# A change to a kernel

A Trainium2 kernel in Tile. Each change is traced through the code before it is run; then its result is given, and at the end why.

## The inputs

From the reference program:

~~~python
kernel_name = 'mk_recurrent_d2_jaxref_r4_2f8faf'
~~~

The reference program's inputs, by name, type and shape:

~~~text
L0_attn_x: float32 [2, 2048, 256]
L0_attn_qkv_w: float32 [256, 768]
L0_attn_qkv_b: float32 [768]
L0_attn_rq_w: float32 [256, 64]
L0_attn_rq_b: float32 [64]
L0_attn_rkv_w: float32 [256, 128]
L0_attn_rkv_b: float32 [128]
L0_attn_rout_w: float32 [64, 256]
L0_attn_rout_b: float32 [256]
L0_attn_out_w: float32 [256, 256]
L0_attn_out_b: float32 [256]
L0_attn_gl_w: float32 [16, 1]
L0_attn_gr_w: float32 [16, 1]
L0_ffn_Wr: float32 [8, 256]
L0_ffn_W1: float32 [8, 256, 1024]
L0_ffn_b1: float32 [8, 1024]
L0_ffn_Wo: float32 [1024, 256]
L0_ffn_bo: float32 [256]
L0_ffn_gamma: float32 [256]
L0_ffn_beta: float32 [256]
L1_attn_ln1_g: float32 [256]
L1_attn_ln1_b: float32 [256]
L1_attn_w_qkv: float32 [256, 768]
L1_attn_b_qkv: float32 [768]
L1_attn_w_out: float32 [256, 256]
L1_attn_b_out: float32 [256]
L1_attn_ln2_g: float32 [256]
L1_attn_ln2_b: float32 [256]
L1_attn_w1: float32 [256, 1024]
L1_attn_b1: float32 [1024]
L1_attn_w2: float32 [1024, 256]
L1_attn_b2: float32 [256]
L1_ffn_wqkv: float32 [2, 256, 1536]
L1_ffn_q_scale: float32 [2, 64]
L1_ffn_k_scale: float32 [2, 64]
L1_ffn_wo: float32 [2, 512, 256]
L1_ffn_ln_g: float32 [2, 256]
L1_ffn_ln_b: float32 [2, 256]
L1_ffn_w1: float32 [2, 256, 1364]
L1_ffn_b1: float32 [2, 1364]
L1_ffn_w2: float32 [2, 682, 256]
L1_ffn_b2: float32 [2, 256]
~~~

## The kernel

This version passes the check below. Parts that the changes do not touch are left out, as marked.

~~~python
from contextlib import ExitStack
import concourse.bass as bass
import concourse.tile as tile
from concourse import mybir
from concourse._compat import with_exitstack
F32 = mybir.dt.float32
AF = mybir.ActivationFunctionType
ALU = mybir.AluOpType
AX = mybir.AxisListType
P = 128
B, S, D = 2, 2048, 256
NT = B * S // P
TPB = S // P
GT = 4
GW = GT * P
NG = NT // GT
GPB = NG // B
E, FF = 8, 1024
I32 = mybir.dt.int32
FT = NT + E - 1
DH, INNER, HID = 64, 512, 682
HC = 6
BIG = 1e30
CAP = 1e29
@with_exitstack
def kernel_body(ctx: ExitStack, tc: tile.TileContext, io: dict, col: dict):
# ... lines 27 to 29 left out
    def sb(pool, shape, tag, bufs=None):
        kw = {} if bufs is None else {"bufs": bufs}
        return pool.tile(list(shape), F32, name=tag, tag=tag, **kw)
    const = ctx.enter_context(tc.tile_pool(name="const", bufs=1, side="left"))
    ps = ctx.enter_context(tc.tile_pool(name="ps", bufs=2, space=PS))
    def bank(tag):
        return ps.tile([P, 512], F32, name=tag, tag=tag, bufs=4 if tag == "s" else 2)
    cst = sb(const, [P, io["cst"].shape[1]], "cst")
    nc.sync.dma_start(cst, io["cst"])
    ident = cst[:, 0:128]
    mask_c, mask_d = cst[:, 128:256], cst[:, 256:448]
    cols = sb(const, io["cols"].shape, "cols")
    nc.sync.dma_start(cols, io["cols"])
    nhalf = sb(const, [P, 16], "nhalf")
    nc.vector.memset(nhalf, -0.5)
    def cc(name, i=0, p=P):
        return cols[0:p, col[name] + i : col[name] + i + 1]
# ... lines 47 to 51 left out
    ati = const.tile([P, NT], I32, name="ati", tag="ati")
    def copy(i, out, in_):
        if i % 2:
            nc.scalar.copy(out, in_)
        else:
            nc.vector.tensor_copy(out, in_)
    def bc(ap, axis, shape):
        return ap.unsqueeze(axis).to_broadcast(list(shape))
    def ln_moments(pool, mv, i, pieces):
        st = sb(pool, [P, 2, 6], "ln_st", 2)
        for j, piece in enumerate(pieces):
            nc.vector.bn_stats(st[:, j, :], piece)
        nc.vector.bn_aggr(mv[:, i, :], st[:, 0 : len(pieces), :].rearrange("p a b -> p (a b)"))
    def ln_rsqrt(rs, mv, eps):
        n = mv.shape[1]
        nc.gpsimd.tensor_scalar(rs, mv[:, :, 1], eps, 1.0, ALU.add, ALU.mult)
        nc.gpsimd.tensor_tensor(rs, rs, nhalf[:, 0:n], ALU.pow)
    def normalize(out, in_, mv, rs, i):
        nc.vector.tensor_scalar(out, in_, mv[:, i, 0:1], rs[:, i : i + 1], ALU.subtract, ALU.mult)
    def in_turn(*lanes):
        order = []
        for i, (a, b, lane) in enumerate(lanes):
            total, at = sum(w for w, _ in lane), 0.0
            for w, do in lane:
                order.append((a + (b - a) * (at + w / 2) / total, i, len(order), do))
                at += w
        for _, _, _, do in sorted(order, key=lambda x: x[:3]):
# ... lines 79 to 89 stand in the diff
                    rhs=kT[32 * s : 32 * s + 32, v, k0 : k0 + 64 * nk],
# ... lines 91 to 100 stand in the diff
                    sc[:, 192 * v : 192 * v + 64 * nk].rearrange("p (k j) -> p k j", j=64),
                    mask[:, mask.shape[1] - 64 * nk :].rearrange("p (k j) -> p k j", j=64),
                    mn[:, v : v + 1],
                )
            for v in range(2):
                w = pr[:, :, v, :]
                nc.scalar.activation(
                    w, w, AF.Exp, bias=mn[:, v : v + 1], scale=-1.0, accum_out=zs[:, v, blk, s : s + 1]
                )
            prs.append(pr)
        return prs
    copies = [0]
    def turned(pool, prs):
        pts = []
        for pr in prs:
            nk = pr.shape[1]
            tp = bank("tp")
            for k in range(nk):
                nc.tensor.transpose(
                    tp[:, k * P : (k + 1) * P], pr[:, k, :, :].rearrange("p v j -> p (v j)"), ident
                )
            pt = sb(pool, [P, nk, P], "pt", 4)
            copies[0] += 1
# ... lines 124 to 133 stand in the diff
                        rhs=pt[64 * v : 64 * v + 64, k, :],
                        start=(k == 0),
                        stop=(k == nk - 1),
                    )
    def sums():
        return [bank("acc").rearrange("p (b q) -> p b q", q=P) for _ in range(2)]
    def sums_out(pool, acc):
        aT = sb(pool, [P, 2, 2, P], "aT", 2)
        for v in range(2):
            copy(v, aT[:, v, :, :], acc[v][:, 0:2, :])
        return aT
    def divided(pool, aT, rz):
        tp = bank("tp").rearrange("p (v b n) -> p v b n", v=2, b=2)
# ... lines 147 to 150 left out
        for e in range(2):
            h = slice(64 * e, 64 * e + 64)
            nc.vector.tensor_tensor(
# ... lines 154 to 156 left out
                ALU.mult,
            )
        return o
    def project_q(hT, w, q, bq, c):
        mm = bank("s")
        for k in range(2):
            nc.tensor.matmul(mm, lhsT=w[:, k, c * P : (c + 1) * P], rhs=hT[:, k, :], start=(k == 0), stop=(k == 1))
        m3 = mm.rearrange("p (b q) -> p b q", q=64)
        be, bo = bq
        nc.scalar.activation(q[:, c, :, 0, :], m3, AF.Identity, bias=be[:, c : c + 1], scale=cc("even"))
        nc.vector.tensor_scalar(q[:, c, :, 1, :], m3, cc("odd"), bo[:, c : c + 1], ALU.mult, ALU.add)
    def project_k(hT, w, kT, bk, c):
        mm = bank("s")
# ... lines 170 to 173 left out
        if c:
            nc.scalar.activation(kT[:, c, P:], mm, AF.Identity, bias=cc(bk, c))
# ... lines 176 to 178 left out
        mm = bank("s")[:, 0 : 2 * P].rearrange("p (b n) -> p b n", b=2)
# ... lines 180 to 193 left out
        be = sb(pool, [P, 2], "bqe", 1)
        bo = sb(pool, [P, 2], "bqo", 1)
        b = cols[:, col[name] : col[name] + 2]
        nc.vector.tensor_scalar(be, b, cc("even"), None, ALU.mult)
        nc.vector.tensor_scalar(bo, b, cc("odd"), None, ALU.mult)
# ... lines 199 to 207 left out
        mm = bank("s")[:, 0:D]
# ... lines 209 to 224 left out
    wq = ctx.enter_context(tc.tile_pool(name="wq", bufs=1, side="left"))
    ph = ctx.enter_context(tc.tile_pool(name="ph", bufs=1, side="left"))
# ... lines 227 to 233 left out
        wqkv_d[l] = sb(wq, [P, 2, 3 * INNER], "d_wqkv")
# ... lines 235 to 246 left out
        xs, h = shifted_rows(pool, what, r), x[:, :, P:D]
# ... lines 248 to 255 left out
    def gate_head(r):
        x = G[:, group(r), :]
        lane = []
        if r < NG:
# ... lines 260 to 264 left out
                d["sg"] = sb(ph, [P, GT, D], "sg", 1)
# ... lines 266 to 273 left out
                nc.gpsimd.tensor_tensor(d["sg"][:, t, :], d["sg"][:, t, :], d["yg"][:, t, :], ALU.mult)
                nc.vector.tensor_tensor(x[:, t, :], x[:, t, :], d["sg"][:, t, :], ALU.add)
                ln_moments(ph, d["mv"], t, [x[:, t, :]])
            lane.append((0.1, fetch))
            lane += [(0.3, lambda t=t: gather(t)) for t in range(GT)]
            lane.append((3, lambda: None))
            lane.append((1, lambda: nc.scalar.activation(d["yg"], d["yg"], AF.Silu)))
            lane += [(1, lambda t=t: residual(t)) for t in range(GT)]
            lane.append((0.1, lambda: nc.sync.dma_start(rows_r[:, group(r), :], x)))
            lane.append((1, lambda: ln_rsqrt(d["rs"], d["mv"], 1e-5)))
            lane.append((2, lambda: None))
            for t in range(GT):
                lane.append((1, lambda t=t: normalize(x[:, t, :], x[:, t, :], d["mv"], d["rs"], t)))
        lane.append((0.1, lambda: shift(ph, "xs_a", r, x)))
        def turn(c):
            if r not in heads:
                heads[r] = sb(ph, [P, 2, GW], "hT", 2)
            tp = bank("tp")
            for t in range(GT):
                nc.tensor.transpose(
                    tp[:, t * P : (t + 1) * P], shifted["xs_a", r][:, t, :] if c else x[:, t, 0:P], ident
                )
            copy(c, heads[r][:, c, :], tp)
        return lane + [(1, lambda: turn(0)), (2, lambda: None), (1, lambda: turn(1))]
    with ExitStack() as l0_ctx, tc.manual_schedule(engines=ordered):
        def pool(name, bufs, side, ctx=l0_ctx):
            return ctx.enter_context(tc.tile_pool(name=name, bufs=bufs, side=side))
        dram = l0_ctx.enter_context(tc.tile_pool(name="dram", bufs=1, space=bass.MemoryType.DRAM))
        wa, pa, l0 = pool("wa", 1, "left"), pool("pa", 2, "left"), pool("l0", 1, "right")
        oh = sb(l0, [P, NT, E], "oh")
# ... lines 304 to 307 left out
        xn = sb(xp, [P, NT, D], "xn")
        for g in range(NG):
            nc.sync.dma_start(xn[:, g * GT : (g + 1) * GT, :], xin[:, g * GT : (g + 1) * GT, :])
            if g == 0:
                wr = sb(l0, [P, 2, E], "wr")
                nc.sync.dma_start(wr, io["WrT"].rearrange("(k p) e -> p k e", p=P))
                wqkv = sb(wa, [P, 2, 3 * D], "wqkv")
                nc.sync.dma_start(wqkv, io["L0_attn_qkv_w"].rearrange("(k p) n -> p k n", p=P))
                rqw = sb(wa, [P, 2, 64], "rqw")
                nc.sync.dma_start(rqw, io["L0_attn_rq_w"].rearrange("(k p) n -> p k n", p=P))
                rkvw = sb(wa, [P, 2, 128], "rkvw")
# ... lines 319 to 326 stand in the diff
        cst_a = sb(wa, [P, io["cst_a"].shape[1]], "cst_a")
        nc.sync.dma_start(cst_a, io["cst_a"])
        mask_a = cst_a[:, 0:192], cst_a[:, 192:384]
        mask_lat = cst_a[:, 384:512]
        desc = cst_a[:, 512:520]
        before = cst_a[:, 520:648]
        starts = cst_a[:, 648 : 648 + NT]
        places = cst_a[:, 648 + NT : 648 + NT + FT]
        bout, gl, gr = rows[:, 0:256], rows[:, 256:272], rows[:, 272:288]
        bv, brout, brv = halves[:, 0:128], halves[:, 128:256], halves[:, 256:288]
        zero = sb(wa, [P, D], "zero")
# ... lines 338 to 346 stand in the diff
            xT = xT_of(g)
            o = oh[:, g * GT : (g + 1) * GT, :]
            def moments(t):
                if not t:
                    d["mv"] = sb(xp, [P, GT, 2], "ln_mv", 3)
                    d["rs"] = sb(xp, [P, GT], "ln_rs", 3)
                ln_moments(xp, d["mv"], t, [xg[:, t, :]])
            def turn(c):
                tp = bank("tp")
                for t in range(GT):
                    nc.tensor.transpose(tp[:, t * P : (t + 1) * P], xg[:, t, c * P : (c + 1) * P], ident)
                copy(c, xT[:, c, :], tp)
            def logits():
                lg = d["lg"] = bank("s")[:, 0 : GT * E].rearrange("p (t e) -> p t e", t=GT)
                for t in range(GT):
                    for k in range(2):
                        nc.tensor.matmul(
                            lg[:, t, :],
                            lhsT=xT[:, k, t * P : (t + 1) * P],
# ... lines 366 to 372 left out
                nc.vector.tensor_tensor(o, o, bc(desc, 1, [P, GT, E]), ALU.mult)
# ... lines 374 to 378 left out
            lane += [(1, lambda c=c: turn(c)) for c in range(2)] + [(1, lambda: None), (1, logits)]
            return lane
        def route():
# ... lines 382 to 389 left out
                d["total"] = sb(xp, [P, NT, E], "total")
# ... lines 391 to 396 left out
                nc.vector.tensor_copy(cum[0], d["total"])
# ... lines 398 to 412 left out
                tiles = sb(xp, [P, E], "tiles")
# ... lines 414 to 423 left out
            def places_of():
# ... lines 425 to 427 left out
                nc.vector.tensor_tensor(row, row, bc(d["first"], 1, [P, NT, E]), ALU.add)
                nc.vector.tensor_tensor(row, row, oh, ALU.mult)
                at = sb(xp, [P, NT], "at")
# ... lines 431 to 444 left out
        pm, late = [], {}
        sorted_tiles = {}
        def open_experts():
            x_ctx.close()
            pm.append(pool("pm", 1, "right"))
            Wo = sb(pm[0], [P, FF // P, D], "Wo")
            nc.sync.dma_start(Wo, io["L0_ffn_Wo"].rearrange("(c p) n -> p c n", p=P))
            rows_b = load_rows(pm[0], "rows_b")
            late.update(Wo=Wo, **{n: rows_b[:, 256 * i : 256 * (i + 1)] for i, n in enumerate(("bo", "gamma", "beta"))})
        def expert_load(i):
            e = nc.sync.value_load(exi[0:1, i : i + 1], min_val=0, max_val=E - 1)
            d = sorted_tiles[i] = {}
            d["w"] = sb(pm[0], [P, 2 * FF + FF // P], "w1", 2)
            nc.sync.dma_start(d["w"], io["W1b"][bass.ds(e, 1), :, :].rearrange("o p n -> p (o n)"))
            d["xs"] = sb(pm[0], [P, D], "xs", 3)
            nc.sync.dma_start(d["xs"], xsort[i * P : (i + 1) * P, :])
        def expert(i):
            d = {}
            def begin():
                if i + 1 < FT:
                    expert_load(i + 1)
                d.update(sorted_tiles.pop(i))
                tp = bank("tp")
                for k in range(2):
                    nc.tensor.transpose(tp[:, k * P : (k + 1) * P], d["xs"][:, k * P : (k + 1) * P], ident)
# ... lines 470 to 472 left out
                nc.gpsimd.tensor_tensor(d["y"], d["xs"], late["bo"], ALU.add)
            def first():
                w = d["w"]
                it = d["it"] = sb(pm[0], [P, FF // P, P], "it", 2)
                for half in range(2):
                    mm = bank("s")
                    for c in range(4):
                        ic = 4 * half + c
                        for k in range(2):
                            nc.tensor.matmul(
                                mm[:, c * P : (c + 1) * P],
                                lhsT=w[:, k * FF + ic * P : k * FF + (ic + 1) * P],
                                rhs=d["xsT"][:, k, :],
                                start=(k == 0),
                                stop=(k == 1),
                            )
                    for c in range(4):
                        ic = 4 * half + c
                        nc.scalar.activation(
                            it[:, ic, :], mm[:, c * P : (c + 1) * P], AF.Gelu, bias=w[:, 2 * FF + ic : 2 * FF + ic + 1]
                        )
            def second(half):
                if not half:
                    d["mm"] = bank("s")
                mm, n = d["mm"], FF // P // 2
                for ic in range(n * half, n * half + n):
                    nc.tensor.matmul(
                        mm[:, 0:D], lhsT=d["it"][:, ic, :], rhs=late["Wo"][:, ic, :], start=(ic == 0), stop=(ic == 2 * n - 1)
                    )
                if half:
                    y = d["y"]
                    nc.vector.tensor_tensor(y, mm[:, 0:D], y, ALU.add)
                    mv = d["mv"] = sb(pm[0], [P, 1, 2], "e_mv", 3)
                    rs = d["rs"] = sb(pm[0], [P, 1], "e_rs", 3)
                    ln_moments(pm[0], mv, 0, [y])
                    ln_rsqrt(rs, mv, 1e-12)
            def end():
                y = d["y"]
                normalize(y, y, d["mv"], d["rs"], 0)
                nc.gpsimd.tensor_tensor(y, y, late["gamma"], ALU.mult)
                nc.gpsimd.tensor_tensor(y, y, late["beta"], ALU.add)
                nc.sync.dma_start(ysort[i * P : (i + 1) * P, :], y)
            return begin, first, lambda: second(0), lambda: second(1), end
# ... lines 516 to 529 left out
            return lane
        groups, values, zss, accs, scores, turns, outs = {}, {}, {}, {}, {}, {}, {}
        def head(g):
            d = groups[g] = {}
            gi = g % GPB
            nl = 16 * gi
            xT = xT_of(g)
# ... lines 537 to 545 stand in the diff
                    nc.gpsimd.tensor_copy(d["pooled"], groups[g - 1]["pooled"])
                    nc.gpsimd.tensor_copy(d["rk"], groups[g - 1]["rk"])
                else:
                    nc.gpsimd.memset(d["pooled"], 0.0)
                    nc.gpsimd.memset(d["rk"], 0.0)
            def pool_tokens():
                nc.vector.tensor_reduce(
# ... lines 553 to 578 stand in the diff
                    for k in range(2):
                        nc.tensor.matmul(
                            mm[64 * v : 64 * v + 64, 0:32],
                            lhsT=pooled[:, k, :],
                            rhs=rkvw[:, k, 64 + 32 * v : 96 + 32 * v],
                            start=(k == 0),
                            stop=(k == 1),
                        )
                nc.vector.scalar_tensor_tensor(d["rv"], mm[:, 0:32], 1.0 / 32, brv, ALU.mult, ALU.add)
            lane = [(0.5, begin), (0.5, pool_tokens)]
            lane += [(1, lambda c=c: project_q(xT, wqkv, d["q"], (bqe, bqo), c)) for c in range(2)]
            lane += [(1, lambda c=c: project_k(xT, wqkv, d["kT"], "a_bk", c)) for c in range(2)]
            return lane + [(1, latent_queries), (1, latent_keys)]
# ... lines 592 to 619 stand in the diff
                    )
            scores["latent", n] = pr, zl
        def scale_latent(n):
            pr, zl = scores["latent", n]
            nc.vector.tensor_scalar(zl, zl, 1e-30, None, ALU.max)
            nc.vector.reciprocal(zl, zl)
            nc.vector.tensor_tensor(pr, pr, bc(zl, 3, [P, 2, 2, 64]), ALU.mult)
        def turn_latent(n):
            pr, _ = scores.pop(("latent", n))
            tp = bank("tp")
            for blk in range(2):
                nc.tensor.transpose(
                    tp[:, blk * P : (blk + 1) * P], pr[:, blk, :, :].rearrange("p v j -> p (v j)"), ident
                )
            pt = turns["latent", n] = sb(pa, [P, 2, P], "ptl", 2)
            nc.scalar.copy(pt.rearrange("p k q -> p (k q)"), tp[:, 0 : 2 * P])
        def total_latent(n):
            accs[n] = sums()
            pt, rv = turns.pop(("latent", n)), groups[n // GT]["rv"]
            for v in range(2):
                nc.tensor.matmul(
                    accs[n][v][32 * v : 32 * v + 32, 2:4, :].rearrange("p b q -> p (b q)"),
                    lhsT=rv[64 * v : 64 * v + 64, :],
                    rhs=pt[64 * v : 64 * v + 64, :, :].rearrange("p b q -> p (b q)"),
                    start=True,
# ... lines 645 to 682 stand in the diff
                    mm[:, 0 : 2 * P].rearrange("p (b n) -> p b n", b=2),
                    bc(brout, 1, [P, 2, P]),
                    ALU.add,
                )
                d["g2"] = sb(pa, [P, 16, 16], "g2")
                nc.gpsimd.tensor_tensor(d["g2"], rem, bc(gr, 1, [P, 16, 16]), ALU.mult)
            return take, spread
        def finish(n):
            d = outs[n]
            def take():
                acc = accs.pop(n)
                d["aT"] = sums_out(pa, acc)
                zs = zss[n]
                nc.vector.tensor_scalar(zs, zs, 1e-30, None, ALU.max)
                nc.vector.reciprocal(zs, zs)
            def divide():
                d["o"] = divided(pa, d["aT"], zss.pop(n))
            lo = lambda: d["o"].rearrange("p b v s d -> p (b v s) d")
            def weigh():
                d["g1"] = sb(pa, [P, 16, 16], "g1")
                nc.gpsimd.tensor_tensor(d["g1"], lo(), bc(gl, 1, [P, 16, 16]), ALU.mult)
                nc.gpsimd.tensor_tensor(d["g1"], d["g1"], d["g2"], ALU.add)
                nc.gpsimd.tensor_tensor(lo(), lo(), d["rem"], ALU.subtract)
            def gate():
                d["gate"] = sb(pa, [P, 16], "gate")
                nc.vector.tensor_reduce(d["gate"], d["g1"], AX.X, ALU.add)
                nc.scalar.activation(d["gate"], d["gate"], AF.Exp, scale=-1.0)
            def mix():
                nc.vector.tensor_scalar(d["gate"], d["gate"], 1.0, None, ALU.add)
                nc.vector.reciprocal(d["gate"], d["gate"])
                nc.vector.tensor_tensor(lo(), lo(), bc(d["gate"], 2, [P, 16, 16]), ALU.mult)
                nc.gpsimd.tensor_tensor(lo(), lo(), d["rem"], ALU.add)
            def back():
                d["oT"] = turned_out(pa, d["o"].rearrange("p b v s d -> p b (v s d)"))
            def out():
                s = sb(pa, [P, D], "s")
                nc.vector.tensor_tensor(s, times_out(d["oT"], outw), bout, ALU.add)
                nc.sync.dma_start(rows_s[:, n, :], s)
                del outs[n]
            return [take, divide, weigh, gate, mix, back, out]
        def attention(g):
            lane = []
            none = lambda: None
# ... lines 726 to 750 stand in the diff
        turn_latent(0)
        flow = experts()
        shares = [0, 0, 0.36, 1, 1, 1, 1, 0.7]
        weight = sum(w for w, _ in flow) / sum(shares)
        sends = [(1, lambda t=t: send(t)) for t in range(NT)]
        for g in range(NG):
            lanes = [(0, 1, attention(g))]
            if g < NG - 1:
                lanes.append((0.05, 0.75, head(g + 1)))
# ... lines 760 to 764 left out
            if g == 2:
                lanes.append((0, 0.56, sends[11:]))
                lanes.append((0.57, 0.62, [(1, open_experts)] + [(1, lambda: expert_load(0))]))
            share, due = [], weight * shares[g]
            while flow and (due > 0 or g == NG - 1):
                due -= flow[0][0]
                share.append(flow.pop(0))
            if share:
                lanes.append((1 - shares[g] if g == 2 else 0, shares[g] if g == NG - 1 else 1, share))
            if g == NG - 2:
                lanes.append((0.5, 1, [(1, lambda: load_wqkv(0))]))
            if g == NG - 1:
                (_, fetch), *rest = gate_head(0)
                lanes += [(0.3, 0.4, [(1, fetch)]), (0.77, 1, rest)]
            in_turn(*lanes)
        for step in finish(NT - 1):
            step()
    wd = ctx.enter_context(tc.tile_pool(name="wd", bufs=1, side="left"))
    with tc.tile_pool(name="pd", bufs=2, side="left") as pd, tc.manual_schedule(engines=ordered):
        NR, NM = 2 * NG, 2 * NT
        wo, w1, w2 = {}, {}, {}
        def load_wo(l):
            wo[l] = sb(wd, [P, INNER // P, D], "d_wo")
            nc.sync.dma_start(wo[l], io["d_wo"][l].rearrange("(k p) n -> p k n", p=P))
        def load_w1(l):
            w1[l] = sb(wd, [P, 2, 2 * HC - 1, P], "d_w1")
            nc.sync.dma_start(
                w1[l].rearrange("p k c n -> p k (c n)"), io["d_w1"][l].rearrange("(k p) n -> p k n", p=P)
# ... lines 793 to 812 left out
        def weigh64(qT, kT, blk, nk):
            banks = [bank("s") for _ in range(2)]
# ... lines 815 to 825 left out
            prs = []
            for sc in banks:
                pr = sb(pd, [P, nk, 2, 64], "pr", 4)
                mn = sb(pd, [P, 2], "mn", 6)
# ... lines 830 to 853 left out
        x1s, tiles, scores, turns, accs, outs = {}, {}, {}, {}, {}, {}
# ... lines 855 to 873 left out
        def prepare(m):
# ... lines 875 to 891 left out
            def values():
# ... lines 893 to 934 left out
            def scale():
# ... lines 936 to 951 left out
        def score(i):
            n, blk = i // 2, i % 2
            scores[i] = weigh64(tiles[n]["0T"], tiles[n]["1T"], blk, min(3, i % (2 * TPB) + 1))
        def turn_weights(i):
            turns[i] = turned(pd, scores.pop(i))
        def sum_block(i):
# ... lines 958 to 962 left out
            keys = [(m, b) for m in (n - 1, n) for b in range(2)][blk : blk + 3][3 - min(3, i % (2 * TPB) + 1) :]
            collect64(turns.pop(i), accs[n], blk, [tiles[m]["v"][:, b, :, :] for m, b in keys])
        def divide(n):
            acc = accs.pop(n)
# ... lines 967 to 1010 left out
        def attention(r):
            lane = []
            for i in range(2 * GT * r, 2 * GT * (r + 1)):
                n, odd = i // 2 - 1, i % 2
                def turn(i=i, n=n, odd=odd):
                    turn_weights(i)
                    if n >= 0 and not odd:
                        divide(n)
                def small(i=i):
                    if i + 1 < 2 * NM:
                        score(i + 1)
                    sum_block(i)
# ... lines 1023 to 1028 left out
        def forward(r, t0=0, nt=GT):
# ... lines 1030 to 1045 left out
            def turn(c):
                tp = bank("tp")
                for i, t in enumerate(ts):
                    nc.tensor.transpose(
                        tp[:, i * P : (i + 1) * P], shifted["xs_b", r][:, t, :] if c else d["h2"][:, t, :], ident
                    )
                out = d["h2T"][:, c, 0:w]
                if c:
                    nc.scalar.activation(out, tp[:, 0:w], AF.Identity, bias=cc(f"d_lb{l}", c), scale=cc(f"d_lg{l}", c))
                else:
                    nc.vector.tensor_scalar(out, tp[:, 0:w], cc(f"d_lg{l}", c), cc(f"d_lb{l}", c), ALU.mult, ALU.add)
            def widen(cs):
# ... lines 1058 to 1067 left out
                for c in cs:
                    ge = sb(pd, [P, GW], "ge")[:, 0:w]
                    if c < HC - 1:
                        gate, linear, n = columns(2 * c), columns(2 * c + 1), P
                    else:
                        both, n = columns(2 * c), 64
                        gate, linear = both[64:P], both[0:64]
# ... lines 1075 to 1111 left out
        for r in range(NR):
            lanes.append((r, r + 1, attention(r)))
            ahead = [prepare(m) for m in range(GT * r + 2, min(GT * r + GT + 2, NM))]
# ... lines 1115 to 1128 left out
    cw_qkv = sb(wq, [P, 2, 3 * D], "d_wqkv")
# ... lines 1130 to 1132 left out
    w1 = sb(wd, [P, 2, 4 * D], "d_w1")
# ... lines 1134 to 1136 left out
    with tc.tile_pool(name="pc", bufs=2, side="left") as pc, tc.manual_schedule(engines=ordered):
# ... lines 1138 to 1144 left out
        groups, values, zss, accs, scores, turns, outs = {}, {}, {}, {}, {}, {}, {}
        def head(g):
# ... lines 1147 to 1169 left out
            def turn(c):
                if not c:
                    d["hT"] = sb(ph, [P, 2, GW], "hT", 2)
                tp = bank("tp")
                for t in range(GT):
                    nc.tensor.transpose(tp[:, t * P : (t + 1) * P], d["h"][:, t, c * P : (c + 1) * P], ident)
                affine(d["hT"][:, c, :], tp, c, "c_ln1_g", "c_ln1_b")
            def keys(c):
                if not c:
                    d["kT"] = sb(pc, [P, 2, P + GW], "kT")
                    if gi:
                        nc.gpsimd.tensor_copy(d["kT"][:, :, 64:P], groups[g - 1]["kT"][:, :, GW + 64 :])
# ... lines 1182 to 1200 left out
        def project_values(n):
            values[n] = project_v(pc, groups[n // GT]["hT"], cw_qkv, bv, n % GT)
        def score(i):
            n, strips = i // 2, ((0, 1), (2, 3))[i % 2]
            if i % 2 == 0:
                zss[n] = sb(pc, [P, 2, 2, 4], "zs", 3)
            g, zs = groups[n // GT], zss[n]
            banks = [bank("s").rearrange("p (b v n) -> p b v n", b=2, v=2) for _ in strips]
            for blk in range(2):
                bi = 2 * (n % GT) + blk
                for v in range(2):
                    for sc, st in zip(banks, strips):
                        h = slice(32 * st, 32 * st + 32)
                        nc.tensor.matmul(
                            sc[:, blk, v, :],
                            lhsT=g["q"][h, v, bi, :, :].rearrange("p e q -> p (e q)"),
                            rhs=g["kT"][h, v, 64 + 64 * bi : 192 + 64 * bi],
                            start=True,
                            stop=True,
                        )
            scores[i] = []
            for sc, st in zip(banks, strips):
                pr = sb(pc, [P, 4, 2, 64], "pr", 4)
                mn = sb(pc, [P, 2, 2], "mn", 6)
                parts = [(blk, v, pr[:, 2 * blk : 2 * blk + 2, v, :]) for blk in range(2) for v in range(2)]
                for blk, v, w in parts:
                    soften(
                        w,
                        sc[:, blk, v, :].rearrange("p (k j) -> p k j", j=64),
                        mask_c.rearrange("p (k j) -> p k j", j=64),
                        mn[:, blk, v : v + 1],
                    )
                for blk, v, w in parts:
                    nc.scalar.activation(
                        w, w, AF.Exp, bias=mn[:, blk, v : v + 1], scale=-1.0, accum_out=zs[:, v, blk, st : st + 1]
                    )
                scores[i].append(pr)
        def total(i):
            n, strips = i // 2, ((0, 1), (2, 3))[i % 2]
            if i % 2 == 0:
                accs[n] = sums()
            acc, pts = accs[n], turns.pop(i)
            before_v = values[n - 1] if n % TPB else zero_v
            vs = [(before_v, 1), (values[n], 0), (values[n], 1)]
            for blk in range(2):
                for k in range(2):
                    vt, h = vs[blk + k]
                    for v in range(2):
                        for pt, st in zip(pts, strips):
                            nc.tensor.matmul(
                                acc[v][32 * st : 32 * st + 32, blk, :],
                                lhsT=vt[64 * v : 64 * v + 64, h, 32 * st : 32 * st + 32],
                                rhs=pt[64 * v : 64 * v + 64, 2 * blk + k, :],
                                start=(k == 0),
                                stop=(k == 1),
                            )
        def finish(n):
            d = {}
            g, t = n // GT, n % GT
            def take():
                nc.vector.reciprocal(zss[n], zss[n])
                d["aT"] = sums_out(pc, accs.pop(n))
            def divide():
                d["o"] = divided(pc, d["aT"], zss.pop(n))
            def back():
# ... lines 1266 to 1273 left out
        def attention(g):
            lane = []
            none = lambda: None
            for n in range(GT * g, GT * (g + 1)):
                take, divide, back, out = finish(n - 1) if n else [none] * 4
                ahead = (lambda n=n: project_values(n + 1)) if n + 1 < NT else none
                for i, among in ((2 * n, (take, divide, back)), (2 * n + 1, (out, ahead, none))):
                    def turn(i=i):
                        turns[i] = turned(pc, scores.pop(i))
# ... lines 1283 to 1287 left out
        def forward(g, t0=0, nt=GT):
# ... lines 1289 to 1302 left out
            def turn(c):
                if not c:
                    d["h2T"] = sb(pc, [P, 2, GW], "h2T", 1)
                tp = bank("tp")
                for i, t in enumerate(ts):
                    nc.tensor.transpose(tp[:, i * P : (i + 1) * P], d["h2"][:, t, c * P : (c + 1) * P], ident)
                affine(d["h2T"][:, c, 0:w], tp[:, 0:w], c, "c_ln2_g", "c_ln2_b")
# ... lines 1310 to 1356 left out
def _constants():
# ... lines 1358 to 1361 left out
    mask_a = [np.where((j3 >= np.maximum(r, low)) & (j3 < r + 128), 0.0, BIG) for low in (1, 0)]
    mask_c = np.where(j <= r + 64, 0.0, BIG)
    mask_d = np.where((j3 >= r) & (j3 <= r + 128), 0.0, BIG)
    mask_lat = np.where(j - 64 < r // 32, 0.0, BIG)
# ... lines 1366 to 1371 left out
    half = np.arange(0, DH, 2, dtype=f)
# ... lines 1373 to 1375 left out
    base = (half + f(0.4 * DH)) / f(1.4 * DH)
    power = (t - f(S // 2)) / f(64.0)
    scale = base[None, :] ** power[:, None]
    cos, sin = np.cos(freqs), np.sin(freqs)
    rot = np.stack([f(-8.0) * cos * scale, cos / scale, f(-8.0) * sin * scale, sin / scale], 1).astype(f)
    return cst, cst_a, np.ascontiguousarray(rot)
# ... lines 1382 to 1386 left out
def _layout(a):
    import numpy as np
    d = {n: a[n] for n in _DIRECT}
    d["WrT"] = a["L0_ffn_Wr"].T
    w1 = a["L0_ffn_W1"].reshape(E, 2, P, FF).transpose(0, 2, 1, 3).reshape(E, P, 2 * FF)
    b1 = a["L0_ffn_b1"].reshape(E, FF // P, P).transpose(0, 2, 1)
    d["W1b"] = np.concatenate([w1, b1], 2)
    d["cst"], d["cst_a"], d["rot"] = _constants()
    w1 = np.zeros((2, D, 2 * HC - 1, P), np.float32)
    lin, gate = (a["L1_ffn_w1"][..., HID * h : HID * (h + 1)] for h in range(2))
    full = HC - 1
    w1[:, :, 0 : 2 * full : 2] = gate[..., : full * P].reshape(2, D, full, P)
    w1[:, :, 1 : 2 * full : 2] = lin[..., : full * P].reshape(2, D, full, P)
    w1[:, :, 2 * full, : HID - full * P] = lin[..., full * P :]
    w1[:, :, 2 * full, 64 : 64 + HID - full * P] = gate[..., full * P :]
    d["d_w1"] = w1.reshape(2, D, (2 * HC - 1) * P)
    w2 = np.zeros((2, HC * P, D), np.float32)
    w2[:, :HID] = a["L1_ffn_w2"]
    d["d_w2"] = w2
    d["d_wo"] = a["L1_ffn_wo"].reshape(2, 2, 2, 2, DH, D).transpose(0, 3, 2, 1, 4, 5).reshape(2, INNER, D)
    col, parts = {}, []
    def add(name, v):
        v = np.asarray(v, np.float32).reshape(-1)
        n = -(-v.size // P)
        c = np.zeros(n * P, np.float32)
        c[: v.size] = v
        col[name] = sum(p.shape[1] for p in parts)
        parts.append(c.reshape(n, P).T)
    odd = (np.arange(P) % 32) // 16
    add("even", np.where(odd == 0, -0.25, 0.0))
# ... lines 1417 to 1424 stand in the diff
    add("c_bk", a["L1_attn_b_qkv"][D : 2 * D])
    for l in range(2):
        add(f"d_lg{l}", a["L1_ffn_ln_g"][l])
        add(f"d_lb{l}", a["L1_ffn_ln_b"][l])
        add(f"d_b1a{l}", a["L1_ffn_b1"][l, :HID])
        add(f"d_b1g{l}", a["L1_ffn_b1"][l, HID:])
    d["cols"] = np.concatenate(parts, 1)
    def row(*vs):
        return np.concatenate([np.asarray(v).reshape(-1) for v in vs])[None, :]
    def even_odd(m):
# ... lines 1435 to 1445 stand in the diff
            a["L0_attn_qkv_b"][2 * D :].reshape(2, P),
            even_odd(a["L0_attn_rout_b"]).reshape(2, P),
            a["L0_attn_rkv_b"][64:].reshape(2, 32),
        ],
        1,
    )
    d["halves_c"] = a["L1_attn_b_qkv"][2 * D :].reshape(2, P)
    d["rows_b"] = row(a["L0_ffn_bo"], a["L0_ffn_gamma"], a["L0_ffn_beta"])
    d["rows_c"] = row(a["L1_attn_b_out"], a["L1_attn_b2"])
    d["rows_d"] = np.concatenate(
        [row(a["L1_ffn_b2"][l], a["L1_ffn_q_scale"][l], a["L1_ffn_k_scale"][l]) for l in range(2)]
    )
    return {n: np.ascontiguousarray(v) for n, v in d.items()}, col
def kernel(**inputs):
    import numpy as np
    import concourse.bacc as bacc
    from concourse.bass_utils import run_bass_kernel_spmd
    arrays, col = _layout({n: np.asarray(v) for n, v in inputs.items()})
    nc = bacc.Bacc("TRN2", target_bir_lowering=False, num_devices=1)
    io = {
        n: nc.dram_tensor(f"in_{n}_dram", v.shape, mybir.dt.from_np(v.dtype), kind="ExternalInput").ap()
        for n, v in arrays.items()
    }
    io["out"] = nc.dram_tensor("out_dram", (B, S, D), F32, kind="ExternalOutput").ap()
    with tile.TileContext(nc) as tc:
        kernel_body(tc, io, col)
    r = run_bass_kernel_spmd(nc, [{f"in_{n}_dram": v for n, v in arrays.items()}], core_ids=[0])
    return r.results[0]["out_dram"]
~~~

## The check

Each version is built for the chip and then run in the instruction-level simulator with its race detector on. The run must end, and the outputs must be finite and agree with the reference within bounds. A version can fail by a data race, a semaphore race, a deadlock, NaN or inf, wrong values, a read of memory that it has not written, or a refusal by the build. The simulator fills memory that was never written with NaN and refuses most reads of bytes that still belong to an earlier tile. Tile gives a tile its slot at its first write; tiles of one tag take their slots in the order in which the code first writes them, while other ready work may be reordered; a deadlock over slots is found when the kernel is built.

## Change 1, to the kernel above

~~~diff
--- before.py
+++ after.py
@@ -79,11 +79,11 @@
             do()
     def soften(pr, sc, mask, mn):
         nc.vector.tensor_tensor_reduce(pr, sc, mask, 1.0, CAP, ALU.add, ALU.min, mn)
-    def weigh16(pool, q, kT, bi, nk, mask, strips, zs, blk):
-        banks = [bank("s") for _ in strips]
+    def weigh16(pool, q, kT, bi, nk, mask, zs, blk, more=None):
+        banks = [bank("s") for _ in range(4)]
         k0 = P + 64 * (bi - nk + 1)
         for v in range(2):
-            for sc, s in zip(banks, strips):
+            for s, sc in enumerate(banks):
                 nc.tensor.matmul(
                     sc[:, 192 * v : 192 * v + 64 * nk],
                     lhsT=q[32 * s : 32 * s + 32, v, bi, :, :].rearrange("p e q -> p (e q)"),
@@ -91,10 +91,12 @@
                     start=True,
                     stop=True,
                 )
+        if more is not None:
+            more([sc[:, 384:448] for sc in banks])
         prs = []
-        for sc, s in zip(banks, strips):
+        for s, sc in enumerate(banks):
             pr = sb(pool, [P, nk, 2, 64], "pr", 4)
-            mn = sb(pool, [P, 2], "mn", 6)
+            mn = sb(pool, [P, 2], "mn", 8)
             for v in range(2):
                 soften(
                     pr[:, :, v, :],
@@ -124,10 +126,10 @@
             copy(copies[0], pt.rearrange("p k q -> p (k q)"), tp[:, 0 : nk * P])
             pts.append(pt)
         return pts
-    def collect16(pts, strips, acc, blk, nk, vs):
+    def collect16(pts, acc, blk, nk, vs):
         for k in range(nk):
             for v in range(2):
-                for pt, s in zip(pts, strips):
+                for s, pt in enumerate(pts):
                     nc.tensor.matmul(
                         acc[v][32 * s : 32 * s + 32, blk, :],
                         lhsT=vs[k][64 * v : 64 * v + 64, 32 * s : 32 * s + 32],
@@ -319,8 +321,8 @@
                 nc.sync.dma_start(rkvw, io["L0_attn_rkv_w"].rearrange("(k p) n -> p k n", p=P))
                 halves = load_halves(wa, "halves_a")
             if g == 1:
-                routw = sb(wa, [64, 2, 2, P], "routw")
-                nc.sync.dma_start(routw, io["a_rout_w"].rearrange("p (a b n) -> p a b n", a=2, b=2))
+                routw = sb(wa, [64, 2, P], "routw")
+                nc.sync.dma_start(routw, io["a_rout_w"].rearrange("p (e n) -> p e n", e=2))
                 outw = sb(wa, [P, 2, D], "outw")
                 nc.sync.dma_start(outw, io["a_out_w"].rearrange("(k p) n -> p k n", p=P))
                 rows = load_rows(wa, "rows_a")
@@ -338,9 +340,9 @@
         nc.vector.memset(zero, 0.0)
         nc.sync.dma_start(xsort.rearrange("(n p) d -> p n d", p=P), bc(zero, 1, [P, FT, D]))
         bqe, bqo = masked_biases(wa, "a_bq")
-        brq = sb(wa, [64, 2], "brq")
-        nc.vector.tensor_scalar(brq[:, 0:1], cc("a_brq", p=64), cc("even", p=64), None, ALU.mult)
-        nc.vector.tensor_scalar(brq[:, 1:2], cc("a_brq", p=64), cc("odd", p=64), None, ALU.mult)
+        brq = sb(wa, [P, 2], "brq")
+        nc.vector.tensor_scalar(brq[:, 0:1], cc("a_brq"), cc("even"), None, ALU.mult)
+        nc.vector.tensor_scalar(brq[:, 1:2], cc("a_brq"), cc("odd"), None, ALU.mult)
         def prep(g):
             d = {}
             xg = xn[:, g * GT : (g + 1) * GT, :]
@@ -537,9 +539,9 @@
             def begin():
                 d["q"] = sb(pa, [P, 2, 2 * GT, 2, 64], "q")
                 d["kT"] = sb(pa, [P, 2, P + GW], "kT")
-                d["rq"] = sb(pa, [64, 2 * GT, 2, 64], "rq")
+                d["rq"] = sb(pa, [P, GT, 2, 64], "rq")
                 d["pooled"] = sb(pa, [P, 2, 64], "pooled")
-                d["rk"] = sb(pa, [64, 64], "rk")
+                d["rk"] = sb(pa, [P, 64], "rk")
                 d["rv"] = sb(pa, [P, 32], "rv")
                 if gi:
                     nc.gpsimd.tensor_copy(d["kT"][:, :, 0:P], groups[g - 1]["kT"][:, :, GW:])
@@ -553,26 +555,33 @@
                     d["pooled"][:, :, nl : nl + 16], xT.rearrange("p k (l w) -> p k l w", w=32), AX.X, ALU.add
                 )
             def latent_queries():
-                mm = bank("s")
+                mm = bank("s")[:, 0 : GW // 2].rearrange("p (t q) -> p t q", q=64)
                 for k in range(2):
-                    nc.tensor.matmul(mm[0:64, :], lhsT=rqw[:, k, :], rhs=xT[:, k, :], start=(k == 0), stop=(k == 1))
-                m3 = mm[0:64, :].rearrange("p (b q) -> p b q", q=64)
+                    for blk in range(2):
+                        nc.tensor.matmul(
+                            mm[64 * blk : 64 * blk + 64],
+                            lhsT=rqw[:, k, :],
+                            rhs=xT[:, k, :].rearrange("p (t b q) -> p b t q", b=2, q=64)[:, blk],
+                            start=(k == 0),
+                            stop=(k == 1),
+                        )
                 rq = d["rq"]
-                nc.scalar.activation(rq[:, :, 0, :], m3, AF.Identity, bias=brq[:, 0:1], scale=cc("even", p=64))
-                nc.vector.tensor_scalar(rq[:, :, 1, :], m3, cc("odd", p=64), brq[:, 1:2], ALU.mult, ALU.add)
+                nc.scalar.activation(rq[:, :, 0, :], mm, AF.Identity, bias=brq[:, 0:1], scale=cc("even"))
+                nc.vector.tensor_scalar(rq[:, :, 1, :], mm, cc("odd"), brq[:, 1:2], ALU.mult, ALU.add)
             def latent_keys():
                 mm = bank("s")
                 pooled = d["pooled"]
                 for k in range(2):
-                    nc.tensor.matmul(
-                        mm[0:64, 0:16],
-                        lhsT=rkvw[:, k, 0:64],
-                        rhs=pooled[:, k, nl : nl + 16],
-                        start=(k == 0),
-                        stop=(k == 1),
-                    )
+                    for h in range(2):
+                        nc.tensor.matmul(
+                            mm[64 * h : 64 * h + 64, 0:16],
+                            lhsT=rkvw[:, k, 0:64],
+                            rhs=pooled[:, k, nl : nl + 16],
+                            start=(k == 0),
+                            stop=(k == 1),
+                        )
                 nc.scalar.activation(
-                    d["rk"][:, nl : nl + 16], mm[0:64, 0:16], AF.Identity, bias=cc("a_brk", p=64), scale=1.0 / 32
+                    d["rk"][:, nl : nl + 16], mm[:, 0:16], AF.Identity, bias=cc("a_brk"), scale=1.0 / 32
                 )
                 mm = bank("s")
                 for v in range(2):
@@ -592,28 +601,29 @@
         def project_values(n):
             g, t = n // GT, n % GT
             values[n] = project_v(pa, xT_of(g), wqkv, bv, t)
-        def weigh_latent(n):
+        def score_latent(n, banks):
             g, t = n // GT, n % GT
             rq, rk = groups[g]["rq"], groups[g]["rk"]
-            banks = [bank("s")[:, 0:P].rearrange("p (b l) -> p b l", b=2) for _ in range(2)]
-            for blk in range(2):
-                for v in range(2):
-                    nc.tensor.matmul(
-                        banks[v][:, blk, :],
-                        lhsT=rq[32 * v : 32 * v + 32, 2 * t + blk, :, :].rearrange("p e q -> p (e q)"),
-                        rhs=rk[32 * v : 32 * v + 32, :],
-                        start=True,
-                        stop=True,
-                    )
+            for s, sc in enumerate(banks):
+                nc.tensor.matmul(
+                    sc,
+                    lhsT=rq[32 * s : 32 * s + 32, t, :, :].rearrange("p e q -> p (e q)"),
+                    rhs=rk[32 * s : 32 * s + 32, :],
+                    start=True,
+                    stop=True,
+                )
+            scores["latent", n] = banks
+        def weigh_latent(n):
+            banks = scores["latent", n]
             pr = sb(pa, [P, 2, 2, 64], "prl", 2)
             mn = sb(pa, [P, 2, 2], "mnl", 2)
             zl = sb(pa, [P, 2, 2], "zl", 2)
-            for v in range(2):
-                for blk in range(2):
+            for blk in range(2):
+                for v in range(2):
                     at = 64 - 2 * (2 * (n % TPB) + blk)
-                    soften(pr[:, blk, v, :], banks[v][:, blk, :], mask_lat[:, at : at + 64], mn[:, blk, v : v + 1])
-            for v in range(2):
-                for blk in range(2):
+                    soften(pr[:, blk, v, :], banks[2 * blk + v], mask_lat[:, at : at + 64], mn[:, blk, v : v + 1])
+            for blk in range(2):
+                for v in range(2):
                     w = pr[:, blk, v, :]
                     nc.scalar.activation(
                         w, w, AF.Exp, bias=mn[:, blk, v : v + 1], scale=-1.0, accum_out=zl[:, blk, v : v + 1]
@@ -645,38 +655,47 @@
                     stop=True,
                 )
         def split(i):
-            n, j = divmod(i, 4)
-            return n, j // 2, ((0, 1), (2, 3))[j % 2], min(3, 2 * (n % TPB) + j // 2 + 1)
+            n, blk = divmod(i, 2)
+            return n, blk, min(3, 2 * (n % TPB) + blk + 1)
         def score(i):
-            n, blk, strips, nk = split(i)
-            if i % 4 == 0:
+            n, blk, nk = split(i)
+            if not blk:
                 zss[n] = sb(pa, [P, 2, 2, 4], "zs", 3)
             d = groups[n // GT]
-            scores[i] = weigh16(pa, d["q"], d["kT"], 2 * (n % GT) + blk, nk, mask_a[blk], strips, zss[n], blk)
-        def turn(i):
-            turns[i] = turned(pa, scores.pop(i))
+            more = (lambda banks: score_latent(n + 1, banks)) if blk and n + 1 < NT else None
+            scores[i] = weigh16(pa, d["q"], d["kT"], 2 * (n % GT) + blk, nk, mask_a[blk], zss[n], blk, more)
+            if more is not None:
+                weigh_latent(n + 1)
+        def turn(i, half):
+            prs = scores[i][2 * half : 2 * half + 2]
+            turns[i] = turns.get(i, []) + turned(pa, prs)
         def total(i):
-            n, blk, strips, nk = split(i)
+            n, blk, nk = split(i)
             keys = [(m, h) for m in (n - 1, n) for h in range(2)][blk : blk + 3][3 - nk :]
-            collect16(turns.pop(i), strips, accs[n], blk, nk, [values[m][:, h, :] for m, h in keys])
+            del scores[i]
+            collect16(turns.pop(i), accs[n], blk, nk, [values[m][:, h, :] for m, h in keys])
         def latent_out(n):
             d = outs[n] = {}
             def take():
-                d["latT"] = sb(pa, [64, 2, P], "latT")
+                d["latT"] = sb(pa, [64, 2, 64], "latT")
                 for v in range(2):
-                    copy(v, d["latT"][32 * v : 32 * v + 32], accs[n][v][32 * v : 32 * v + 32, 2:4, :])
+                    h = slice(32 * v, 32 * v + 32)
+                    lat = d["latT"][h]
+                    acc = accs[n][v][h, 2:4, :].rearrange("p b (e q) -> p b e q", e=2)
+                    first, second = (cols[h, col[name] : col[name] + 1] for name in ("first", "second"))
+                    nc.scalar.activation(lat, acc[:, :, 0, :], AF.Copy, scale=first)
+                    nc.vector.scalar_tensor_tensor(lat, acc[:, :, 1, :], second, lat, ALU.mult, ALU.add)
             def spread():
                 mm = bank("s")
                 for blk in range(2):
                     for e in range(2):
-                        for f in range(2):
-                            nc.tensor.matmul(
-                                mm[64 * e : 64 * e + 64, blk * P : (blk + 1) * P],
-                                lhsT=d["latT"][:, blk, 64 * f : 64 * f + 64],
-                                rhs=routw[:, f, e, :],
-                                start=(f == 0),
-                                stop=(f == 1),
-                            )
+                        nc.tensor.matmul(
+                            mm[64 * e : 64 * e + 64, blk * P : (blk + 1) * P],
+                            lhsT=d["latT"][:, blk, :],
+                            rhs=routw[:, e, :],
+                            start=True,
+                            stop=True,
+                        )
                 rem = d["rem"] = sb(pa, [P, 16, 16], "rem")
                 nc.vector.tensor_tensor(
                     rem.rearrange("p (b h) d -> p b (h d)", b=2),
@@ -726,25 +745,30 @@
             for n in range(GT * g, GT * (g + 1)):
                 take, divide, weigh, gate, mix, back, out = finish(n - 1) if n else [none] * 7
                 take_latent, spread = latent_out(n)
-                ahead = [none] * 4
+                ahead = [none] * 3
                 if n + 1 < NT:
-                    ahead = [lambda f=f, n=n: f(n + 1) for f in (weigh_latent, scale_latent, turn_latent, project_values)]
+                    ahead = [lambda f=f, n=n: f(n + 1) for f in (scale_latent, turn_latent, project_values)]
                 among = [
-                    [[take], [divide, lambda n=n: total_latent(n)], [weigh]],
-                    [[take_latent], [gate], []],
-                    [[mix, spread], [ahead[0]], [back]],
-                    [[ahead[3], ahead[1]], [out], [ahead[2]]],
+                    [[take], [lambda n=n: total_latent(n)], [divide, take_latent, weigh, spread]],
+                    [[gate, ahead[0]], [], [mix, ahead[2], back, out, ahead[1]]],
                 ]
-                for j in range(4):
-                    i = 4 * n + j
-                    lane += [(1, lambda i=i: turn(i))] + [(0.3, f) for f in among[j][0]]
-                    if i + 1 < 4 * NT:
-                        lane.append((1, lambda i=i: score(i + 1)))
-                    lane += [(0.3, f) for f in among[j][1]] + [(1, lambda i=i: total(i))]
-                    lane += [(0.3, f) for f in among[j][2]]
+                for blk in range(2):
+                    i = 2 * n + blk
+                    def small(i=i, within=among[blk][1]):
+                        turn(i, 1)
+                        if i + 1 < 2 * NT:
+                            score(i + 1)
+                        for f in within:
+                            f()
+                        total(i)
+                    lane += [(1, lambda i=i: turn(i, 0))] + [(0.5, f) for f in among[blk][0]]
+                    lane += [(1, none), (2, small), (1, none)]
+                    for f in among[blk][2]:
+                        lane += [(0.5, f), (0.5, none)]
             return lane
         in_turn((0, 1, prep(0)), (0.5, 1.5, prep(1)), (0.9, 1.8, head(0)))
         project_values(0)
+        score_latent(0, [bank("s")[:, 0:64] for _ in range(4)])
         weigh_latent(0)
         score(0)
         scale_latent(0)
@@ -1417,8 +1441,10 @@
     add("odd", np.where(odd == 1, -0.25, 0.0))
     add("a_bq", a["L0_attn_qkv_b"][:D])
     add("a_bk", a["L0_attn_qkv_b"][D : 2 * D])
-    add("a_brq", a["L0_attn_rq_b"])
-    add("a_brk", a["L0_attn_rkv_b"][:64])
+    add("first", odd == 0)
+    add("second", odd == 1)
+    add("a_brq", np.tile(a["L0_attn_rq_b"], 2))
+    add("a_brk", np.tile(a["L0_attn_rkv_b"][:64], 2))
     for n in ("ln1_g", "ln1_b", "ln2_g", "ln2_b", "b1"):
         add("c_" + n, a["L1_attn_" + n])
     add("c_bq", a["L1_attn_b_qkv"][:D])
@@ -1435,11 +1461,8 @@
         return m.reshape(2, 4, 2, 16, -1).transpose(2, 0, 1, 3, 4).reshape(2, P, -1)
     d["a_out_w"] = even_odd(a["L0_attn_out_w"]).reshape(D, D)
     d["c_out_w"] = even_odd(a["L1_attn_w_out"]).reshape(D, D)
-    rout = even_odd(a["L0_attn_rout_w"].T).transpose(0, 2, 1).reshape(2, 2, 2, 16, P)
-    d["a_rout_w"] = np.zeros((2, 2, 16, 2, 2, P), np.float32)
-    for f in range(2):
-        d["a_rout_w"][:, f, :, f] = rout[:, :, f].transpose(1, 2, 0, 3)
-    d["a_rout_w"] = d["a_rout_w"].reshape(64, 4 * P)
+    rout = even_odd(a["L0_attn_rout_w"].T).transpose(0, 2, 1)
+    d["a_rout_w"] = rout.transpose(1, 0, 2).reshape(64, 2 * P)
     d["rows_a"] = row(a["L0_attn_out_b"], a["L0_attn_gl_w"], a["L0_attn_gr_w"])
     d["halves_a"] = np.concatenate(
         [
~~~

### Trace

1. The hunks in order.
- `weigh16`: four `bank("s")` at once instead of two, a `more` callback given columns 384:448 of each, and `mn` bufs 6 to 8.
- `collect16`: strips come from the order of `pts`.
- `routw` becomes [64,2,128], and `brq` covers 128 partitions.
- `head`: `rq` becomes [128,4,2,64] and `rk` [128,64]. `latent_queries` and `latent_keys` write both partition halves.
- `score_latent` and `weigh_latent` are split, with results in the spare columns.
- `split`/`score`/`turn`/`total` step by two per tile. `take` folds `latT` to [64,2,64], and `spread` uses one matmul per output.
- `attention`: a new lane built on `small`.
- Prologue: `score_latent(0, ...)` on four `s` banks.
- Layout: columns `first` and `second`, tiled `a_brq`/`a_brk`, smaller `a_rout_w`.

2. Do the spare columns collide with scores? Scores use `192 * v : 192 * v + 64 * nk`, at most 0:384. Latent columns 384:448 end at byte 1792 of 2048. Every one of these matmuls is `start=True, stop=True`. The Trainium skill's PSUM page says that a first matmul clears bits over the bank and quadrants but leaves data. Nothing accumulates later in these banks, so the scores survive.

3. Do different row tiles meet in one bank? Scores use `q[32*s...]` into bank s, and latent uses `rq[32*s...]` into `banks[s]`. It is the same row tile per bank. In `collect16`, rows 64*v go only to `acc[v]`; `total_latent` does the same. Closed.

4. `latent_queries`: rhs `"p (t b q) -> p b t q"` then `[:, blk]` is [128,4,64], 256 columns. The output `mm[64*blk:64*blk+64]` is [64,4,64]. The two open groups sit in different quadrants. Strip 32*s then means blk = s//2, v = s%2. `weigh_latent` reads `banks[2 * blk + v]`, which agrees. `rk` is written in both halves, and `a_brk` is tiled to 128 values. The gpsimd memset and copy also cover the whole `rk`.

5. `take`: `acc[:, :, 0, :]` times `first`, plus `acc[:, :, 1, :]` times `second`. The old weights had row (v,f,16) nonzero only for its own f, with `latT[..., 64*f:...]`. Here `odd = (p % 32)//16` is that f, so the fold matches. Operands all start at partition 32*v, and only one tensor input is PSUM. `rout.transpose(1,0,2)` gives [64,2,128], matching `"p (e n)"`. Values hold.

6. Is the next group's `rq` written before `score_latent(n+1)`? Per tile the lane weighs 9.5 + 11 = 20.5, so a group weighs 82. For n = 4g+3, `small(2n)` has its centre at 61.5 + 3.5 = 65, or 0.79. `head(g + 1)` ends at 0.75. `latent_keys` is its last item, so it comes first. Closed.

7. Order within a tile: `small(2n)` scores 2n+1 and runs `weigh_latent(n+1)`. Then `among[1][0]` holds `scale_latent(n+1)` and the last item is `turn_latent(n+1)`. `total_latent(n)` runs inside `small(2n)` before `total(2n)`, so `accs[n]` exists. `take` of n-1 precedes it, and so does the previous `take_latent`. `spread(n)` writes `rem` while n-1's is live until `mix`: two live, `pa` has 2.

8. `pr` and `pt`, 4 slots each. `turn(i, 1)` precedes `score(i + 1)`, so all four `pr` of i have been transposed in code order. `total(i)` precedes `turn(i+1, 0)`, so all four `pt` are free. `turns[i]` is appended half 0 then half 1, so strips are 0..3. Closed.

9. The `s` slots: `bufs=4 if tag == "s"`. `weigh16` takes all four. Its first four matmuls (v = 0, s = 0..3) write four different banks before any `soften` is emitted. Does another lane hold an `s` bank across a lane item? `second(0)` does `d["mm"] = bank("s")` and writes it with ic 0..3. The bank is last read by `nc.vector.tensor_tensor(y, mm[:, 0:D], y, ALU.add)` in `second(1)`. These are returned as separate steps `lambda: second(0), lambda: second(1)`.

10. If `small` falls between them, `mm` holds one slot and three remain. Strip 3's first matmul in `weigh16` needs a fourth. The slot frees only after `second(1)`'s matmuls and vector read, which stand later in code. The block runs under `tc.manual_schedule(engines=ordered)`. If TensorE is in that list, `second(1)` cannot pass the blocked matmul. The three filled banks' softens come later and do not help either: `for v in range(2)` puts a second matmul on bank 0 behind the blocked one, so no bank of this score can be released. That is a cycle. The old code needed 2 + 1 = 3 of 4 slots.

11. Does `small` fall there? Lines 516 to 529, the expert flow's weights, are left out, so the exact hit is not printed. There are FT = 39 calls of `expert(i)` with five steps, 195 steps over shares totalling 5.06, about 38.5 per full group. Scores sit at 0.043, 0.165, 0.293, 0.415, 0.543, 0.665, 0.793 and 0.915 of each group. With equal weights and steps in plain order, group 5 begins near phase 2 of 5 (0.36 of a share at g = 2 shifts all phases). Its scores then fall at phases 3.6, 3.3, 3.3, 3.0 and so on, and the held interval runs from about 2.5 to 3.5. About 7.7 calls of `expert(i)` against 8 scores per group means that the phase drifts slowly through all positions over more than four groups. A miss on every one of about 40 scores needs the two halves to be adjacent within one item. Any pipelining that puts another expert's steps between the halves lengthens the hold.

12. `d["lg"] = bank("s")` in `logits` is also kept in the dict. Its reader is in left-out lines; if it is a later lane item, prep lanes carry the same hazard. `project_q`, `project_k`, `latent_queries` and `spread` take and drain their bank within one item, so they do not.

13. Prologue: `score_latent(0)` fills four banks, then `weigh_latent(0)` reads them before `score(0)`. The preceding `in_turn` has finished its lanes, so nothing is held. Closed.

14. Space: `rq` falls from 4096 to 2048 bytes per slot, and `routw` and `latT` halve. `mn` grows by two tiny slots. No shortage.

15. Weighing: numerics, bank sharing and initialisation close. The open fault is that a score needs all four `s` slots while an expert's second product keeps one across lane items. It depends on the hidden spacing and on TensorE being in `ordered`, but drift makes a hit very likely. The forecast is a slot deadlock, found when the kernel is built.

Verdict before the run: it deadlocks (chance of passing: 30 in 100).

### Result

The version deadlocked.

~~~text
DeadlockException: Deadlock detected!
Tile d_wqkv_18852 (needed by I-18853, InstDMACopy from kernel.py::237) is waiting for a slot of tag 'd_wqkv' (without tag= or offset=, a tile's tag is its name) of pool 'wq' (bufs=1); all of that tag's slots are held by d_wqkv_10141.
Tile sg_12029 (needed by I-12030, InstDMACopy from kernel.py::268) is waiting for a slot of tag 'sg' (without tag= or offset=, a tile's tag is its name) of pool 'ph' (bufs=1); all of that tag's slots are held by sg_11091.
Tile xs_4338 (needed by I-4339, InstDMACopy from kernel.py::462) is waiting for a slot of tag 'xs' (without tag= or offset=, a tile's tag is its name) of pool 'pm' (bufs=3); all of that tag's slots are held by xs_3733, xs_3934, xs_4126.
Tile s_3822 (needed by I-3826, InstMatmult from kernel.py::87) is waiting for a slot of tag 's' (without tag= or offset=, a tile's tag is its name) of pool 'ps' (bufs=4); all of that tag's slots are held by s_3753, s_3819, s_3820, s_3821.
Tile w1_4124 (needed by I-4125, InstDMACopy from kernel.py::460) is waiting for a slot of tag 'w1' (without tag= or offset=, a tile's tag is its name) of pool 'pm' (bufs=2); all of that tag's slots are held by w1_3731, w1_3932.
If the tiles on a line above must be live at the same time, raise bufs= for their tag or give some of them another tag.
  line 1493, in kernel: with tile.TileContext(nc) as tc:
~~~

## Trying a fix

Step 10 of the trace found this fault. `s_3822`, needed by the matmul I-3826 of line 87, is the fourth bank of a `weigh16`; `s_3819` to `s_3821` are its other three. `s_3753` is then likely the `d["mm"]` that an expert keeps from `second(0)` to `second(1)`.

~~~diff
--- before.py
+++ after.py
@@ -494,19 +494,16 @@
                             it[:, ic, :], mm[:, c * P : (c + 1) * P], AF.Gelu, bias=w[:, 2 * FF + ic : 2 * FF + ic + 1]
                         )
-            def second(half):
-                if not half:
-                    d["mm"] = bank("s")
-                mm, n = d["mm"], FF // P // 2
-                for ic in range(n * half, n * half + n):
+            def second():
+                mm, n = bank("s"), FF // P
+                for ic in range(n):
                     nc.tensor.matmul(
-                        mm[:, 0:D], lhsT=d["it"][:, ic, :], rhs=late["Wo"][:, ic, :], start=(ic == 0), stop=(ic == 2 * n - 1)
+                        mm[:, 0:D], lhsT=d["it"][:, ic, :], rhs=late["Wo"][:, ic, :], start=(ic == 0), stop=(ic == n - 1)
                     )
-                if half:
-                    y = d["y"]
-                    nc.vector.tensor_tensor(y, mm[:, 0:D], y, ALU.add)
-                    mv = d["mv"] = sb(pm[0], [P, 1, 2], "e_mv", 3)
-                    rs = d["rs"] = sb(pm[0], [P, 1], "e_rs", 3)
-                    ln_moments(pm[0], mv, 0, [y])
-                    ln_rsqrt(rs, mv, 1e-12)
+                y = d["y"]
+                nc.vector.tensor_tensor(y, mm[:, 0:D], y, ALU.add)
+                mv = d["mv"] = sb(pm[0], [P, 1, 2], "e_mv", 3)
+                rs = d["rs"] = sb(pm[0], [P, 1], "e_rs", 3)
+                ln_moments(pm[0], mv, 0, [y])
+                ln_rsqrt(rs, mv, 1e-12)
             def end():
                 y = d["y"]
@@ -515,5 +512,5 @@
                 nc.gpsimd.tensor_tensor(y, y, late["beta"], ALU.add)
                 nc.sync.dma_start(ysort[i * P : (i + 1) * P, :], y)
-            return begin, first, lambda: second(0), lambda: second(1), end
+            return begin, first, lambda: None, second, end
         def experts():
             steps = [expert(i) for i in range(FT)]
~~~

All eight matmuls and the vector read now stand in one item, at the old place of `second(1)`, so no expert bank is open when a score asks for four. Five steps are still returned, and `it` keeps its last reader's place, so no slot is held longer. `logits` ends its lane, so its bank is likely drained there. The remaining risks are a bank held in left-out lines and values that the deadlock hid; both look small. Chance of passing: 80 in 100.

The patched version passed the check.

The pass confirms that `s_3753` was the expert's bank, which the cause only called likely. The patched version was not run on a chip. The patch cures the fault and adds no wait. It gives up spreading the expert's product over two lane items: the first four matmuls now stand in the later one, and an empty step remains. The product and its add could instead stand in the earlier item; that placement was not run. No value fault was hidden.

## Why change 1 failed

A tile holds its slot until its last access, and an engine that keeps the code's order cannot reach a release that stands behind a blocked instruction. The rule rests on the code and the build's message. Before change 1, `weigh16` took one bank for each of two strips, so a score and the expert's open bank fitted together in the tag's slots.

On a chip. The build stops while the instructions are being ordered, so no program exists and nothing reaches a chip.

The trace in hindsight. The forecast of a deadlock was right, and steps 9 and 10 decided it.

Step 11 has a false number. It says "group 5 begins near phase 2 of 5"; on its own assumptions, 0.36 + 2 = 2.36 shares at 38.5 steps give about 90.9 steps, a phase near 1. The listed "3.6, 3.3, 3.3, 3.0" become about 2.6, 2.3, 2.2 and 1.9. The step rested on left-out expert weights, so the hit itself was a guess, which the result settles.

Step 10 left open whether TensorE is in `ordered`; the deadlock fits that it is. Step 12's doubt about `d["lg"]` is no fault under this check, because the patched version keeps those lines and passes.

To carry over. When a change makes one step hold more slots of a tag at once, look in every interleaved lane for a tile of that tag that is taken in one lane item and last used in a later one, add it to the count, and compare the sum with the tag's `bufs`.
